# A change to a kernel

A Trainium2 kernel in raw Bass. Each change is traced through the code before it is run; then its result is given, and at the end why.

## The inputs

From the reference program:

~~~python
kernel_name = 'mk_metaformer_d2_conv_nchw1024_r4_eab985'
~~~

The reference program's inputs, by name, type and shape:

~~~text
x: float32 [4, 256, 24, 24]
L0_conv_global_token: float32 [1, 1, 64]
L0_conv_in_proj_w: float32 [256, 64]
L0_conv_conv_w: float32 [128, 4]
L0_conv_conv_b: float32 [128]
L0_conv_x_proj_w: float32 [36, 128]
L0_conv_dt_proj_w: float32 [128, 4]
L0_conv_dt_proj_b: float32 [128]
L0_conv_A_log: float32 [128, 16]
L0_conv_D: float32 [128]
L0_conv_out_proj_w: float32 [64, 128]
L0_ffn_router_w: float32 [8, 256]
L0_ffn_w_gate: float32 [8, 256, 512]
L0_ffn_w_up: float32 [8, 256, 512]
L0_ffn_w_down: float32 [8, 512, 256]
L0_ffn_sg: float32 [256, 512]
L0_ffn_su: float32 [256, 512]
L0_ffn_sd: float32 [512, 256]
L1_conv_global_token: float32 [1, 1, 64]
L1_conv_in_proj_w: float32 [256, 64]
L1_conv_conv_w: float32 [128, 4]
L1_conv_conv_b: float32 [128]
L1_conv_x_proj_w: float32 [36, 128]
L1_conv_dt_proj_w: float32 [128, 4]
L1_conv_dt_proj_b: float32 [128]
L1_conv_A_log: float32 [128, 16]
L1_conv_D: float32 [128]
L1_conv_out_proj_w: float32 [64, 128]
L1_ffn_router_w: float32 [8, 256]
L1_ffn_w1: float32 [8, 256, 1024]
L1_ffn_b1: float32 [8, 1024]
L1_ffn_w2: float32 [8, 1024, 256]
L1_ffn_b2: float32 [8, 256]
~~~

## The kernel

This version passes the check below. Parts that the changes do not touch are left out, as marked.

~~~python
from contextlib import ExitStack
import concourse.bass as bass
from concourse import mybir
F32 = mybir.dt.float32
I32 = mybir.dt.int32
U32 = mybir.dt.uint32
ALU = mybir.AluOpType
ACT = mybir.ActivationFunctionType
AX_X = mybir.AxisListType.X
P = 128
B, C, H, W = 4, 256, 24, 24
HW = H * W
TT = 96
ROWS = TT // W
TPB = HW // TT
NT = B * TPB
GT = 3
R = 2
DM, DI, DS, DC, DR = C // 4, 128, 16, 4, 4
LSEQ = HW * R * R + 1
BANK = 512
CPB = 5
NCH = B * CPB
TC = 462
PAD = DC - 1
LPAD = PAD + CPB * TC
CW = TC + PAD
NG, DG = 4, 32
NM, NS = 4, 4
ITEMS = NG * NM
REP_ROWS = 2 * NG + 2 * NM
# ... lines 32 to 47 left out
NE, TOPK = 8, (2, 1)
# ... lines 49 to 55 left out
CAP = -(-3 * B * HW // (2 * NE))
CT = 108
CTILES = CAP // CT
assert CTILES * CT == CAP and RTILES % 2 == 0 and STILES % 2 == 0 and B * HW % P == 0
assert NE * CAP + B * HW <= SLOTS0
assert R * DM == P and NS * DG == P and CPB * TC >= LSEQ and NG * DG == DI and NM * NS == DS and TC <= BANK
def memory(nc, ctx, phase, used):
    def sb(name, shape, dt=F32):
        return ctx.enter_context(nc.sbuf_tensor(f"{phase}_{name}", shape, dt))
    def ps(name, shape, dt=F32):
        return ctx.enter_context(nc.psum_tensor(f"{phase}_{name}", shape, dt))
    def sem(name):
# ... lines 68 to 84 stand in the diff
    NW = 13
    routed = g["xs"][B * HW:SLOTS0, :].rearrange("(n p r) c -> n p (r c)", p=P, r=4)
    def sync(sp):
# ... lines 88 to 113 stand in the diff
        pool.memset(g["sel"][:, :, :], 0.0).then_inc(pool_steps, 1)
        pool.wait_ge(pool_steps, 3)
        pool.affine_select(out=g["ident"][:, :], in_=g["ident"][:, :], compare_op=ALU.not_equal, fill=1.0,
                           base=0, pattern=[[-1, P]], channel_multiplier=1).then_inc(ident_ready, 1)
        for l in range(2):
            pool.memset(g["mamba"][l]["wz"][0:DM, :], 0.0).then_inc(wz_zeroed, 1)
        pool.memset(zero[:, :], 0.0).then_inc(zeroed, 1)
# ... lines 121 to 126 left out
    def tensor(pe, t):
        b, j = divmod(t, TPB)
        if t == 0:
# ... lines 130 to 178 stand in the diff
    def gpsimd_tile(pool, t):
        if t >= NB:
            pool.wait_ge(ready, t - NB + 1)
        for c in range(top):
            if t >= NB:
                pool.wait_ge(fetched[c][t % NB], 16 * (t // NB))
# ... lines 185 to 196 stand in the diff
        for c in range(top):
            last = c == top - 1
            dve.wait_ge(fetched[c][t % NB], times)
            if c:
                dve.wait_ge(part_ready, t + 1)
            dst = T[:, t, :] if last else part[:, t % NB, :]
            ins = nc.vector.scalar_tensor_tensor(out=dst, in0=rows[:, t % NB, c, :], scalar=g["share"][:, c, t:t + 1],
                                                 in1=src, op0=ALU.mult, op1=ALU.add)
            if not last:
                ins.then_inc(part_ready, 1)
                src = part[:, t % NB, :]
            elif not shared:
                ins.then_inc(ready, 1)
        if shared:
            ins.then_inc(summed, 1)
            dve.wait_ge(summed, t + 1)
            dve.wait_ge(s_fetched[t % NB], times)
# ... lines 214 to 329 stand in the diff
        T, m, sel = g["T"], g["mamba"][l], g["sel"]
        xs = sb("xs", [P, CW - 1])
# ... lines 332 to 335 left out
        rep = sb("rep", [P, 2 * REP_ROWS, TC])
        dbu, hc = sb("dbu", [P, 4, TC]), sb("hc", [P, HCD, TC])
        hcp, last = sb("hcp", [P, HCP, TC]), sb("last", [P, NP_, TC])
        carry = sb("carry", [P, ITEMS])
        y = sb("y", [P, (NCH + 1) * TC])
# ... lines 341 to 346 stand in the diff
        front_mm, front_act, front_dve, front_pool = sem("front_mm"), sem("front_act"), sem("front_dve"), sem("front_pool")
# ... lines 348 to 353 left out
        half_ready, vare_ready, rstd_ready = sem("half_ready"), sem("vare_ready"), sem("rstd_ready")
        MM_U, MM_Z, MM_DT, MM_BC, MMS = 1, 2, 3, 4, 4
# ... lines 356 to 361 stand in the diff
                return tile[:, k % UBUFS, :]
            return tile[:, bass.ds(eng.snap(k % UBUFS), 1), :]
        @block.sync
        def _(sp):
            def load_xs(k):
                for s in range(2):
                    src = g["seq"][bass.ds(k, 1), :, s:s + CW - 1].rearrange("o c n -> (o c) n")
# ... lines 369 to 375 left out
            def store_bc(k):
                rows = bc_scratch(k).rearrange("o w n -> (o w) n")
                sp.wait_ge(front_act, START + ACTS * k + A_BC)
                sp.dma_start(rows, bc[:, :]).then_inc(bc_stored, 16)
            def store_dt(k):
                sp.wait_ge(front_pool, START + k + 1)
                for q in range(NG):
                    rows = g["dt_rows"].rearrange("(d w q) n -> q d w n", w=2, q=NG)[q]
                    sp.dma_start(rows, dd[q * DG:(q + 1) * DG, :, :]).then_inc(dt_stored, 16)
            def replicate_bc(k):
                rows, row = bc_scratch(k), rep_row(k)
                sp.wait_ge(bc_stored, 16 * (k + 1))
                for s in range(NS):
                    src = rows.rearrange("o (s w) n -> s (o w n)", s=NS)[s:s + 1]
                    sp.dma_start(rep[s * DG:(s + 1) * DG, bass.ds(row + 2 * NG, 2 * NM), :].rearrange("p w n -> p (w n)"),
                                 src.broadcast_to([DG, 2 * NM * TC])).then_inc(rep_loaded, 16)
            def replicate_dt(k):
                row = rep_row(k)
                src = g["dt_rows"].rearrange("(d w) n -> d (w n)", d=DG)
                sp.wait_ge(dt_stored, 16 * NG * (k + 1))
# ... lines 396 to 412 stand in the diff
                replicas_before = sp.snap(replicas)
                items_before = START + ITEMS * k
# ... lines 415 to 424 left out
                store_bc(k + 2)
# ... lines 426 to 431 stand in the diff
                pe.sem_inc(s, START)
            def prep_u(k):
                pe.wait_ge(xs_loaded, 32 * (k + 1))
                pe.wait_ge(front_dve, START + DVES * k)
                nc.tensor.matmul(front[:, 0, 0:TC], m["wu"][:, 0, :], xs[:, 0:TC], start=True, stop=False)
                nc.tensor.matmul(front[:, 0, 0:TC], m["wu"][:, 1, :], xs[:, 2:2 + TC],
                                 start=False, stop=True).then_inc(front_mm, 1)
            def prep_z(k):
                nc.tensor.matmul(front[:, 1, 0:TC], m["wz"][:, :], xs[:, 2:2 + TC],
                                 start=True, stop=True).then_inc(front_mm, 1)
            def prep_dt(k):
                pe.wait_ge(front_act, START + ACTS * k + A_Z)
                nc.tensor.matmul(front[:, 0, 0:TC], m["wdt"][:, :], chunk_of(pe, u, k),
                                 start=True, stop=True).then_inc(front_mm, 1)
# ... lines 446 to 456 stand in the diff
                pe.wait_ge(y_ready, START + k)
                nc.tensor.matmul(ysum[:, 0:TC], m["diag"][:, :], chunk_of(pe, u, k), start=True, stop=False)
                for at, i in enumerate(SUM_ORDER):
                    end = at == ITEMS - 1
# ... lines 461 to 481 left out
                    mm = nc.tensor.matmul(out[:, q, :], yp[:, b % 2, q, j * TT:(j + 1) * TT], m["wout"][:, :],
                                          start=True, stop=True, skip_group_check=True)
# ... lines 484 to 489 left out
        def _(act):
# ... lines 491 to 499 left out
            def prep_silu(k):
                act.wait_ge(front_mm, START + MMS * k + MM_Z)
                act.wait_ge(y_ready, START + k - UBUFS + 1)
                nc.scalar.activation(out_of(u, k), front[:, 0, 0:TC], ACT.Silu, bias=conv_b).then_inc(front_act, 1)
                nc.scalar.activation(out_of(sz, k), front[:, 1, 0:TC], ACT.Silu).then_inc(front_act, 1)
# ... lines 505 to 511 left out
            def prep_one(k):
                act.wait_ge(front_act, START + ACTS * k + A_EXP)
                nc.scalar.activation(front[:, 0, 0:TC], ex[:, :], ACT.Copy, bias=1.0).then_inc(front_act, 1)
# ... lines 515 to 517 left out
            def prep_bc(k):
                act.wait_ge(front_mm, START + MMS * k + MM_BC)
# ... lines 520 to 531 stand in the diff
                    k = pair * 2 + par
                    act.wait_ge(rep_loaded, 16 * REPS * (k + 1))
                    for i in range(ITEMS):
                        free = i - STATE_GAP[i]
                        before = 0 if free >= 0 else 1
                        free %= ITEMS
# ... lines 538 to 555 left out
            for b in range(B):
# ... lines 557 to 559 left out
                for i in range(R):
                    src, dst = planes(b, i)
                    nc.scalar.activation(dst, src, ACT.Copy).then_inc(unshuffled, 1)
        @block.gpsimd
        def _(pool):
            for s in (dbu_ready, front_pool, hcp_ready):
                pool.sem_inc(s, START)
            at = pool.alloc_register(f"pool_row{l}")
            def prep(k):
                pool.wait_ge(front_dve, START + DVES * k + D_DT)
                if isinstance(k, int):
                    u_k = u[:, k % UBUFS, :]
                else:
# ... lines 573 to 579 stand in the diff
                    first = par * REP_ROWS
                    pool.wait_ge(rep_loaded, 16 * REPS * (k + 1))
                    def read_out(i):
                        n = ON_POOL.index(i)
                        pool.wait_ge(scan_done, START + ITEMS * k + i + 1)
# ... lines 585 to 587 left out
                    for i in range(ITEMS):
                        pool.wait_ge(scan_done, START + ITEMS * k + i - 3)
                        pool.tensor_tensor(dbu[:, i % 4, :], rep[:, first + NG + i // NM, :], rep[:, first + 2 * NG + i % NM, :],
                                           ALU.mult).then_inc(dbu_ready, 1)
                        if i == AT_DTU:
                            prep(k + 1)
                        if i - 3 in ON_POOL:
                            read_out(i - 3)
# ... lines 596 to 603 stand in the diff
                pool.tensor_tensor(g["rstd"][:, own], vare[:, own], mhalf[:, :], ALU.pow).then_inc(rstd_ready, 1)
        @block.vector
        def _(dve):
# ... lines 607 to 609 left out
            def prep_rr(k):
                dve.wait_ge(front_act, START + ACTS * k + A_ONE)
                nc.vector.scalar_tensor_tensor(out=rr[:, :], in0=front[:, 0, 0:TC], scalar=1.0, in1=ex[:, :],
                                               op0=ALU.subtract, op1=ALU.subtract).then_inc(front_dve, 1)
            def prep_dt(k):
                done = START + DVES * k
                dve.wait_ge(front_act, START + ACTS * k + A_LN)
                dve.wait_ge(front_dve, done + D_R)
                nc.vector.tensor_tensor(front[:, 1, 0:TC], front[:, 1, 0:TC], rr[:, :], ALU.subtract).then_inc(front_dve, 1)
                if not (isinstance(k, int) and k == 0):
# ... lines 620 to 628 stand in the diff
                own = y[:, k * TC:(k + 1) * TC] if isinstance(k, int) else y[:, bass.ds(k * TC, TC)]
                nc.vector.tensor_tensor(own, ysum[:, 0:TC], chunk_of(dve, sz, k + UBUFS - 1), ALU.mult).then_inc(y_ready, 1)
            nc.vector.memset(ysum[:, 0:TC], 0.0).then_inc(gate_zeroed, 1)
            nc.vector.memset(sz[:, UBUFS - 1, :], 0.0).then_inc(gate_zeroed, 1)
            dve.wait_ge(gate_zeroed, 2)
            with dve.Fori(0, B) as b:
# ... lines 635 to 691 left out
                    nc.vector.tensor_scalar(vare[:, own], g["mv"][:, own, 1], 1e-5, None, ALU.add).then_inc(vare_ready, 1)
def phase_route(nc, a, g, l, prefetch):
    top = TOPK[l]
    with ExitStack() as ctx:
        sb, ps, sem = memory(nc, ctx, f"route{l}", g["used"])
        T, ident = g["T"], g["ident"]
        mv, rstd = g["mv"], g["rstd"]
# ... lines 699 to 705 left out
        both, picked = sb("both", [TT, NE, NT]), sb("picked", [TT, NE, NT])
        before, ones = sb("before", [TT, TT]), sb("ones", [TT, TT])
# ... lines 708 to 710 left out
        tiles, ends, first = sb("tiles", [TT, NE]), sb("ends", [TT, NE]), sb("first", [TT, NE])
        slotf, kept = sb("slotf", [TT, 2, NT]), sb("kept", [TT, NT])
        token, base = sb("token", [TT, NT]), sb("base", [TT, NT])
        tile_id, passed, owner = sb("tile_id", [1, RTILES, NE]), sb("passed", [1, RTILES, NE]), sb("owner", [1, RTILES])
        dif, ee, den, prob = sb("dif", [TT, NT, NE]), sb("ee", [TT, NT, NE]), sb("den", [TT, NT]), sb("prob", [TT, NT])
        tp, lgp = ps("tp", [P, 2, BANK]), ps("lgp", [TT, B, BANK])
        rank_ps, tot_ps = ps("rank", [TT, BANK]), ps("tot_ps", [TT, BANK])
        top_steps = sem("top_steps")
        xn_ready, turned, xT_ready, scored = sem("xn_ready"), sem("turned"), sem("xT_ready"), sem("scored")
        consts, wr_loaded, one_ready, counted = sem("consts"), sem("wr_loaded"), sem("one_ready"), sem("counted")
        steps, exp_asked, exp_ready, slots_ready = sem("steps"), sem("exp_asked"), sem("exp_ready"), sem("slots_ready")
        straight = sem("straight")
        block = ctx.enter_context(nc.Block())
        @block.sync
        def _(sp):
            sp.dma_start(wr[:, :, :], a[f"L{l}_wrT"].rearrange("(k p) e -> p k e", p=P)).then_inc(wr_loaded, 16)
            prefetch(sp)
            if l == 0:
                for t in range(NT):
                    sp.wait_ge(xn_ready, t + 1)
                    sp.dma_start(g["xs"][t * TT:(t + 1) * TT, :], xn[:, t, :]).then_inc(straight, 16)
                sp.wait_ge(straight, 16 * NT)
# ... lines 733 to 772 left out
        def _(act):
            for t in range(NT):
                act.wait_ge(turned, t + 1)
                if t >= 2:
                    act.wait_ge(scored, t - 1)
                nc.scalar.activation(xT[:, t % 2, :], tp[:, t % 2, 0:2 * TT], ACT.Copy).then_inc(xT_ready, 1)
            act.wait_ge(exp_asked, 1)
            if l == 0:
                nc.scalar.activation(ee[:, :, 0], dif[:, :, 0], ACT.Exp).then_inc(exp_ready, 1)
            else:
                nc.scalar.activation(ee[:, :, :], dif[:, :, :], ACT.Exp).then_inc(exp_ready, 1)
# ... lines 784 to 872 left out
    sb, ps, sem = memory(nc, ctx, "weights0", g["used"])
# ... lines 874 to 877 left out
        for which, src in ((0, w_g), (1, w_u)):
# ... lines 879 to 890 left out
        sb, ps, sem = memory(nc, ctx, "experts0", g["used"])
        ident, wgu, wd = g["ident"], w["gu"], w["d"]
        xs, xT = sb("xs", [P, 2, C]), sb("xT", [P, 2, C])
        sg, h, hT, eo = sb("sg", [P, 2, F0]), sb("h", [P, 2, F0]), sb("hT", [P, 2, F0]), sb("eo", [P, 2, C])
        tp, gate, up = ps("tp", [P, BANK]), ps("gate", [P, 2, BANK]), ps("up", [P, 2, BANK])
        htp, down = ps("htp", [P, BANK]), ps("down", [P, 2, BANK])
        sent = sem("sent")
        x_loaded, stored = [sem("x_loaded0"), sem("x_loaded1")], [sem("stored0"), sem("stored1")]
        turned, xT_ready, gate_done, up_done = sem("turned"), sem("xT_ready"), sem("gate_done"), sem("up_done")
        sg_ready, h_ready, h_turned, hT_ready = sem("sg_ready"), sem("h_ready"), sem("h_turned"), sem("hT_ready")
        down_done, eo_ready = sem("down_done"), sem("eo_ready")
        block = ctx.enter_context(nc.Block())
# ... lines 903 to 906 left out
        def _(pool):
            scatter(nc, pool, g, TOPK[0], sent)
# ... lines 909 to 1048 left out
        def _(dve):
            dve.sem_inc(h_ready, START)
            with dve.Fori(0, TILES // 2) as i:
                for off in range(2):
                    n, par, _ = tile(i, off)
                    dve.wait_ge(sg_ready, n + 1)
                    dve.wait_ge(up_done, n + 1)
                    dve.wait_ge(h_turned, START + n - 1)
                    nc.vector.tensor_tensor(h[:, par, :], sg[:, par, :], up[:, par, :], ALU.mult).then_inc(h_ready, 1)
def weights1(nc, a, g, ctx):
    sb, ps, sem = memory(nc, ctx, "weights1", g["used"])
# ... lines 1060 to 1076 left out
        sb, ps, sem = memory(nc, ctx, "experts1", g["used"])
        ident = g["ident"]
        w1, w2, b1, b2, w_loaded, bias_loaded = (w[n] for n in ("1", "2", "b1", "b2", "loaded", "bias_loaded"))
        xs, xT = sb("xs", [CT, 2, CTILES, C]), sb("xT", [P, 2, 2, CAP])
        hT, eo = sb("hT", [P, FC1, CAP]), sb("eo", [CT, 2, CTILES, C])
        tp, hid, down = ps("tp", [P, 2, BANK]), ps("hid", [P, 2, BANK]), ps("down", [P, 2, BANK])
        sent = sem("sent")
        x_loaded, stored = ([sem(f"{n}{i}") for i in range(2)] for n in ("x_loaded", "stored"))
        turned, xT_ready, hid_done, hT_ready = sem("turned"), sem("xT_ready"), sem("hid_done"), sem("hT_ready")
        down_done, eo_ready = sem("down_done"), sem("eo_ready")
        block = ctx.enter_context(nc.Block())
# ... lines 1088 to 1142 left out
        def _(act):
            act.sem_inc(hT_ready, START)
            act.wait_ge(bias_loaded, 32)
            def body(e, par, m, last):
                act.wait_ge(down_done, START + CTILES * e)
                for f in range(FC1):
                    bias = b1[:, e, f:f + 1] if isinstance(e, int) else b1[:, bass.ds(e, 1), f:f + 1]
                    act.wait_ge(hid_done, FC1 * e + f + 1)
                    nc.scalar.activation(hT[:, f, :], hid[:, f % 2, 0:CAP], ACT.Gelu,
                                         bias=bias).then_inc(hT_ready, 1)
            every(act, body)
# ... lines 1154 to 1174 left out
        def _(pool):
            def body(e, par, m, last):
                rows = e * CAP if isinstance(e, int) else pool.snap(e * CAP)
                pool.wait_ge(eo_ready, START + CTILES * (e + 1))
                pool.dma_start(g["eo"][bass.ds(rows, CAP), :].rearrange("(i p) c -> p i c", p=CT),
                               eo[:, par, :, :]).then_inc(stored[par], 16)
            scatter(nc, pool, g, TOPK[1], sent)
            every(pool, body)
            for par in range(2):
                pool.wait_ge(stored[par], 16 * (NE // 2))
def phase_output(nc, a, g):
    with ExitStack() as ctx:
        sb, ps, sem = memory(nc, ctx, "output", g["used"])
        yc = sb("yc", [P, B * 2, HW])
        tp = ps("tp", [P, 4, BANK])
        turned, copied, stored = sem("turned"), sem("copied"), sem("stored")
        tiles = combined_tiles(nc, a, g, ctx, 1)
        block = ctx.enter_context(nc.Block())
        @block.gpsimd
        def _(pool):
            for t in range(NT):
                tiles["gpsimd_tile"](pool, t)
        @block.vector
        def _(dve):
            for t in range(NT):
                tiles["vector"](dve, t)
        @block.tensor
        def _(pe):
            for t in range(NT):
                pe.wait_ge(tiles["ready"], t + 1)
                if t >= 4:
                    pe.wait_ge(copied, t - 3)
                for k in range(2):
                    mm = nc.tensor.transpose(tp[:, t % 4, k * TT:(k + 1) * TT], g["T"][:, t, k * P:(k + 1) * P],
                                             g["ident"][0:TT, 0:TT])
                mm.then_inc(turned, 1)
        @block.scalar
        def _(act):
            for t in range(NT):
                b, j = divmod(t, TPB)
                act.wait_ge(turned, t + 1)
                nc.scalar.activation(yc[:, 2 * b:2 * b + 2, j * TT:(j + 1) * TT],
                                     tp[:, t % 4, 0:2 * TT].rearrange("p (k n) -> p k n", k=2), ACT.Copy).then_inc(copied, 1)
        @block.sync
        def _(sp):
            for b in range(B):
                sp.wait_ge(copied, TPB * (b + 1))
                sp.dma_start(a["out"][b].rearrange("(k p) h w -> p k (h w)", p=P),
                             yc[:, 2 * b:2 * b + 2, :]).then_inc(stored, 16)
            sp.wait_ge(stored, 16 * B)
def build(nc, a):
    with ExitStack() as ctx:
        sb, ps, sem = memory(nc, ctx, "all", [])
        g = {"used": [], "T": sb("T", [TT, NT, C]), "ident": sb("ident", [P, P]), "fold": sb("fold", [P, DG]),
             "sel": sb("sel", [P, NG, P]), "mamba": []}
        for l in range(2):
            g["mamba"].append({n: sb(f"m{l}_{n}", s) for n, s in (
                ("wu", [P, 2, DI]), ("wz", [P, DI]), ("wdt", [P, DI]), ("wbc", [P, 2 * DS]),
                ("wout", [P, DM]), ("vec", [P, 3]), ("diag", [P, DI]), ("acol", [P, ITEMS]))})
        g["seq"] = nc.dram_tensor("seq_scratch", (NCH + 3, DM, CW), F32, kind="Internal").ap()
        g["dt_rows"] = nc.dram_tensor("dt_rows", (2 * P, TC), F32, kind="Internal").ap()
        g["bc_rows"] = nc.dram_tensor("bc_rows", (2, 2 * DS, TC), F32, kind="Internal").ap()
        g["xs"] = nc.dram_tensor("slot_rows", (SLOTS0, C), F32, kind="Internal").ap()
        g["eo"] = nc.dram_tensor("expert_rows", (SLOTS0, C), F32, kind="Internal").ap()
        g["slot"] = sb("slot", [TT, 2, NT], I32)
        g["share"] = sb("share", [TT, 2, NT])
# ... lines 1241 to 1247 stand in the diff
                g["xn"] = ffn.enter_context(nc.sbuf_tensor(f"xn{l}", [TT, NT, C], F32))
                w, prefetch = weights(nc, a, g, ffn)
                phase_route(nc, a, g, l, prefetch)
                phase_experts(nc, a, g, w)
            if l == 0:
                nc.clear_and_free_semaphores(g["used"])
# ... lines 1254 to 1289 left out
~~~

## The check

Each version is built for the chip and then run in the instruction-level simulator with its race detector on. The run must end, and the outputs must be finite and agree with the reference within bounds. A version can fail by a data race, a semaphore race, a deadlock, NaN or inf, wrong values, a read of memory that it has not written, or a refusal by the build. The simulator fills memory that was never written with NaN and refuses most reads of bytes that still belong to an earlier tile.

## Change 1, to the kernel above

~~~diff
--- before.py
+++ after.py
@@ -68,17 +68,19 @@
         used.append(nc.alloc_semaphore(f"{phase}_{name}"))
         return used[-1]
     return sb, ps, sem
-def x_tiles(nc, a, g, ctx):
+def x_tiles(nc, a, g, ctx, room, tp, wp):
     sb, ps, sem = memory(nc, ctx, "setup", g["used"])
-    xc = sb("xc", [P, B * 2, HW])
-    raw = [{n: sb(f"raw{l}_{n}", s) for n, s in (
-        ("winT", [P, DI]), ("cw", [P, 2, DI]), ("alog", [P, ITEMS]),
-        ("wxT", [DR, DI]), ("wdtT", [DR, DI]))} for l in range(2)]
+    xc = room[:, 0:2 * B * HW].rearrange("p (k n) -> p k n", k=2 * B)
+    raw, at = [], 2 * B * HW
+    for l in range(2):
+        raw.append({"winT": room[:, at:at + DI],
+                    "cw": room[:, at + DI:at + 3 * DI].rearrange("p (k n) -> p k n", k=2),
+                    "wxT": room[0:DR, at + 3 * DI:at + 4 * DI], "wdtT": room[0:DR, at + 4 * DI:at + 5 * DI],
+                    "alog": room[:, at + 5 * DI:at + 5 * DI + ITEMS]})
+        at += 5 * DI + ITEMS
     zero = sb("zero", [P, 4 * C])
-    tp = ps("tp", [P, 4, BANK])
-    wp = ps("wp", [P, BANK])
     ready, zeroed, zero_stored = sem("t_copied"), sem("zeroed"), sem("zero_stored")
-    x_loaded, w_loaded = [sem(f"x_loaded{b}") for b in range(B)], sem("w_loaded")
+    x_loaded, w_loaded = [sem(f"x_loaded{b}") for b in range(B)], [sem(f"w_loaded{l}") for l in range(2)]
     ident_ready, x_turned = sem("ident_ready"), sem("x_turned")
     fold_multiplied, pool_steps, exp_ready, act_copied = sem("fold_multiplied"), sem("pool_steps"), sem("exp_ready"), sem("act_copied")
     wz_zeroed, sel_ready, vec_steps = sem("wz_zeroed"), sem("sel_ready"), sem("vec_steps")
@@ -88,26 +90,30 @@
         for b in range(B):
             sp.dma_start(xc[:, 2 * b:2 * b + 2, :],
                          a["x"][b].rearrange("(k p) h w -> p k (h w)", p=P)).then_inc(x_loaded[b], 16)
+    def sync_weights(sp, l):
         sp.wait_ge(wz_zeroed, 2)
-        for l in range(2):
-            w, m = raw[l], g["mamba"][l]
-            for s in range(2):
-                sp.dma_start(w["winT"][s * DM:(s + 1) * DM, :], a[f"L{l}_winT"][:, 0:DI]).then_inc(w_loaded, 16)
-                for pair in range(2):
-                    tap = a[f"L{l}_cwT"][2 * pair + s:2 * pair + s + 1, :].broadcast_to([DM, DI])
-                    sp.dma_start(w["cw"][s * DM:(s + 1) * DM, pair, :], tap).then_inc(w_loaded, 16)
-            sp.dma_start(m["wz"][DM:P, :], a[f"L{l}_winT"][:, DI:2 * DI]).then_inc(w_loaded, 16)
-            sp.dma_start(w["alog"][:, :], a[f"L{l}_alog"]).then_inc(w_loaded, 16)
-            sp.dma_start(w["wxT"][:, :], a[f"L{l}_xpw"][0:DR, :]).then_inc(w_loaded, 16)
-            sp.dma_start(w["wdtT"][:, :], a[f"L{l}_dtwT"]).then_inc(w_loaded, 16)
-            sp.dma_start(m["wbc"][:, :], a[f"L{l}_bcT"]).then_inc(w_loaded, 16)
-            sp.dma_start(m["wout"][:, :], a[f"L{l}_woT"]).then_inc(w_loaded, 16)
-            sp.dma_start(m["vec"][:, :], a[f"L{l}_vec"]).then_inc(w_loaded, 16)
-        sp.wait_ge(zeroed, 1)
+        w, m = raw[l], g["mamba"][l]
+        for s in range(2):
+            sp.dma_start(w["winT"][s * DM:(s + 1) * DM, :], a[f"L{l}_winT"][:, 0:DI]).then_inc(w_loaded[l], 16)
+            for pair in range(2):
+                tap = a[f"L{l}_cwT"][2 * pair + s:2 * pair + s + 1, :].broadcast_to([DM, DI])
+                sp.dma_start(w["cw"][s * DM:(s + 1) * DM, pair, :], tap).then_inc(w_loaded[l], 16)
+        sp.dma_start(m["wz"][DM:P, :], a[f"L{l}_winT"][:, DI:2 * DI]).then_inc(w_loaded[l], 16)
+        sp.dma_start(w["alog"], a[f"L{l}_alog"]).then_inc(w_loaded[l], 16)
+        sp.dma_start(w["wxT"], a[f"L{l}_xpw"][0:DR, :]).then_inc(w_loaded[l], 16)
+        sp.dma_start(w["wdtT"], a[f"L{l}_dtwT"]).then_inc(w_loaded[l], 16)
+        sp.dma_start(m["wbc"][:, :], a[f"L{l}_bcT"]).then_inc(w_loaded[l], 16)
+        sp.dma_start(m["wout"][:, :], a[f"L{l}_woT"]).then_inc(w_loaded[l], 16)
+        sp.dma_start(m["vec"][:, :], a[f"L{l}_vec"]).then_inc(w_loaded[l], 16)
+    def sync_zero(sp):
         for n in range(routed.shape[0]):
             sp.dma_start(routed[n], zero[:, :]).then_inc(zero_stored, 16)
-    def sync_end(sp):
         sp.wait_ge(zero_stored, 16 * routed.shape[0])
+    def room_free(sp):
+        sp.wait_ge(x_turned, NT)
+        sp.wait_ge(fold_multiplied, 2)
+        sp.wait_ge(exp_ready, 2)
+        sp.wait_ge(vec_steps, 8)
     def gpsimd(pool):
         pool.memset(g["ident"][:, :], 0.0).then_inc(pool_steps, 1)
         pool.memset(g["fold"][:, :], 0.0).then_inc(pool_steps, 1)
@@ -130,49 +136,53 @@
             pe.wait_ge(ident_ready, 1)
         if j == 0:
             pe.wait_ge(x_loaded[b], 16)
-        if t >= 4:
-            pe.wait_ge(ready, t - 3)
+        if t >= 3:
+            pe.wait_ge(ready, t - 2)
         for k in range(2):
-            mm = nc.tensor.transpose(tp[0:TT, t % 4, k * P:(k + 1) * P],
+            mm = nc.tensor.transpose(tp[0:TT, t % 3, k * P:(k + 1) * P],
                                      xc[:, 2 * b + k, j * TT:(j + 1) * TT], g["ident"][:, :])
         mm.then_inc(x_turned, 1)
-    def tensor_end(pe):
-        pe.wait_ge(w_loaded, 16 * 2 * NW)
-        for l in range(2):
-            if l == 1:
-                pe.wait_ge(act_copied, 1)
-            nc.tensor.matmul(wp[:, 0:DI], raw[l]["wxT"][:, :], raw[l]["wdtT"][:, :],
-                             start=True, stop=True).then_inc(fold_multiplied, 1)
-    def scalar_end(act):
-        act.wait_ge(w_loaded, 16 * 2 * NW)
-        for l in range(2):
-            nc.scalar.activation(g["mamba"][l]["acol"][:, :], raw[l]["alog"][:, :], ACT.Exp).then_inc(exp_ready, 1)
-            act.wait_ge(fold_multiplied, l + 1)
-            nc.scalar.activation(g["mamba"][l]["wdt"][:, :], wp[:, 0:DI], ACT.Copy).then_inc(act_copied, 1)
-    def scalar(act, t):
-        act.wait_ge(x_turned, t + 1)
-        nc.scalar.activation(g["T"][:, t, :], tp[0:TT, t % 4, 0:C], ACT.Copy).then_inc(ready, 1)
-    def vector_end(dve):
-        dve.wait_ge(w_loaded, 16 * 2 * NW)
-        for l in range(2):
-            m = g["mamba"][l]
-            nc.vector.tensor_scalar(m["diag"][:, :], g["ident"][:, :], m["vec"][:, 2:3], None, ALU.mult).then_inc(vec_steps, 1)
-            for pair in range(2):
-                nc.vector.tensor_tensor(m["wu"][:, pair, :], raw[l]["winT"][:, :], raw[l]["cw"][:, pair, :],
-                                        ALU.mult).then_inc(vec_steps, 1)
-            dve.wait_ge(exp_ready, l + 1)
-            nc.vector.tensor_scalar(m["acol"][:, :], m["acol"][:, :], -1.0, None, ALU.mult).then_inc(vec_steps, 1)
+    def tensor_weights(pe, l):
+        pe.wait_ge(w_loaded[l], 16 * NW)
+        if l == 1:
+            pe.wait_ge(act_copied, 1)
+        nc.tensor.matmul(wp[:, 0:DI], raw[l]["wxT"], raw[l]["wdtT"],
+                         start=True, stop=True).then_inc(fold_multiplied, 1)
+    def scalar_weights(act, l):
+        act.wait_ge(w_loaded[l], 16 * NW)
+        nc.scalar.activation(g["mamba"][l]["acol"][:, :], raw[l]["alog"], ACT.Exp).then_inc(exp_ready, 1)
+        act.wait_ge(fold_multiplied, l + 1)
+        nc.scalar.activation(g["mamba"][l]["wdt"][:, :], wp[:, 0:DI], ACT.Copy).then_inc(act_copied, 1)
+    def vector(dve, t):
+        dve.wait_ge(x_turned, t + 1)
+        nc.vector.tensor_copy(g["T"][:, t, :], tp[0:TT, t % 3, 0:C]).then_inc(ready, 1)
+    def vector_weights(dve, l):
+        dve.wait_ge(w_loaded[l], 16 * NW)
+        m = g["mamba"][l]
+        nc.vector.tensor_scalar(m["diag"][:, :], g["ident"][:, :], m["vec"][:, 2:3], None, ALU.mult).then_inc(vec_steps, 1)
+        for pair in range(2):
+            nc.vector.tensor_tensor(m["wu"][:, pair, :], raw[l]["winT"], raw[l]["cw"][:, pair, :],
+                                    ALU.mult).then_inc(vec_steps, 1)
+        dve.wait_ge(exp_ready, l + 1)
+        nc.vector.tensor_scalar(m["acol"][:, :], m["acol"][:, :], -1.0, None, ALU.mult).then_inc(vec_steps, 1)
     def nothing(*_):
         pass
-    return {"ready": ready, "sync": sync, "sync_end": sync_end, "gpsimd": gpsimd, "gpsimd_tile": nothing, "tensor": tensor,
-            "tensor_end": tensor_end, "scalar": scalar, "scalar_end": scalar_end, "vector": nothing, "vector_end": vector_end}
-def combined_tiles(nc, a, g, ctx, l):
+    return {"ready": ready, "sync": sync, "sync_weights": sync_weights, "sync_zero": sync_zero, "room_free": room_free,
+            "gpsimd": gpsimd, "gpsimd_tile": nothing, "tensor": tensor, "tensor_weights": tensor_weights, "scalar": nothing,
+            "scalar_weights": scalar_weights, "vector": vector, "vector_weights": vector_weights,
+            "zero": zero, "zeroed": zeroed, "act_copied": act_copied, "vec_steps": vec_steps}
+def combined_tiles(nc, a, g, ctx, l, room=None):
     top, shared = TOPK[l], l == 0
     NB = 4
     sb, ps, sem = memory(nc, ctx, f"combine{l}", g["used"])
     T = g["T"]
-    rows, srow = sb("rows", [TT, NB, top, C]), sb("srow", [TT, NB, C])
-    part = sb("part", [TT, NB, C])
+    if room is None:
+        rows, part = sb("rows", [TT, NB, top, C]), sb("part", [TT, NB, C])
+    else:
+        at = NB * top * C
+        rows = room[0:TT, 0:at].rearrange("p (n k c) -> p n k c", n=NB, k=top)
+        srow = room[0:TT, at:at + NB * C].rearrange("p (n c) -> p n c", n=NB)
+        part = room[0:TT, at + NB * C:at + 2 * NB * C].rearrange("p (n c) -> p n c", n=NB)
     fetched = [[sem(f"fetched{c}_{i}") for i in range(NB)] for c in range(top)]
     s_fetched = [sem(f"s_fetched{i}") for i in range(NB)]
     ready, part_ready, summed = sem("ready"), sem("part_ready"), sem("summed")
@@ -185,12 +195,16 @@
             at = g["slot"][:, c if shared else 1, t:t + 1]
             pool.indirect_dma_start(out=rows[:, t % NB, c, :], out_offset=None, in_=g["eo"][:, :],
                                     in_offset=bass.IndirectOffsetOnAxis(ap=at, axis=0)).then_inc(fetched[c][t % NB], 16)
-    def sync(sp):
-        if shared:
-            for t in range(NT):
-                if t >= NB:
-                    sp.wait_ge(ready, t - NB + 1)
-                sp.dma_start(srow[:, t % NB, :], g["eo"][t * TT:(t + 1) * TT, :]).then_inc(s_fetched[t % NB], 16)
+    def scalar(act, t):
+        first = range(NB) if t == 0 else range(t + NB - 1, t + NB)
+        for n in first:
+            if n >= NT:
+                continue
+            if n >= NB:
+                act.wait_ge(ready, n - NB + 1)
+            act.dma_start(srow[:, n % NB, :], g["eo"][n * TT:(n + 1) * TT, :]).then_inc(s_fetched[n % NB], 16)
+    def room_free(sp):
+        sp.wait_ge(ready, NT)
     def vector(dve, t):
         times = 16 * (t // NB + 1)
         src = T[:, t, :]
@@ -214,116 +228,8 @@
             nc.vector.tensor_tensor(T[:, t, :], T[:, t, :], srow[:, t % NB, :], ALU.add).then_inc(ready, 1)
     def nothing(*_):
         pass
-    return {"ready": ready, "sync": sync, "sync_end": nothing, "gpsimd": nothing, "gpsimd_tile": gpsimd_tile, "tensor": nothing,
-            "tensor_end": nothing, "scalar": nothing, "scalar_end": nothing, "vector": vector, "vector_end": nothing}
-def phase_sequence(nc, a, g, l):
-    with ExitStack() as ctx:
-        sb, ps, sem = memory(nc, ctx, f"seq{l}", g["used"])
-        T = g["T"]
-        tiles = x_tiles(nc, a, g, ctx) if l == 0 else combined_tiles(nc, a, g, ctx, 0)
-        ready = tiles["ready"]
-        stats, mv = sb("stats", [TT, NT, 6]), sb("mv", [TT, NT, 2])
-        vare, rstd, mhalf = sb("vare", [TT, NT]), sb("rstd", [TT, NT]), sb("mhalf", [TT, GT])
-        tn = sb("tn", [TT, 2 * GT, R * R, DM])
-        sq = sb("sq", [DM, B + 1, LPAD])
-        token = sb("token", [DM, 1])
-        tp = ps("tp", [P, 2, BANK])
-        stat_steps, vare_ready, half_ready, rstd_ready = sem("stat_steps"), sem("vare_ready"), sem("half_ready"), sem("rstd_ready")
-        tn_ready, turned, placed = sem("tn_ready"), sem("turned"), sem("placed")
-        padded, token_loaded, stored = sem("padded"), sem("token_loaded"), sem("stored")
-        LAG = 2 * GT - 1
-        block = ctx.enter_context(nc.Block())
-        @block.gpsimd
-        def _(pool):
-            tiles["gpsimd"](pool)
-            pool.memset(mhalf[:, :], -0.5).then_inc(half_ready, 1)
-            pool.memset(sq[:, 0:B, 0:PAD], 0.0).then_inc(padded, 1)
-            pool.memset(sq[:, 0:B, PAD + LSEQ:LPAD], 0.0).then_inc(padded, 1)
-            pool.memset(sq[:, B, 0:CW], 0.0).then_inc(padded, 1)
-            pool.wait_ge(token_loaded, 16)
-            pool.tensor_copy(sq[:, 0:B, PAD:PAD + 1], token[:, :].unsqueeze(1).broadcast_to([DM, B, 1])).then_inc(padded, 1)
-            pool.wait_ge(half_ready, 1)
-            def power(k):
-                own = slice(k * GT, (k + 1) * GT)
-                pool.wait_ge(vare_ready, k + 1)
-                pool.tensor_tensor(rstd[:, own], vare[:, own], mhalf[:, :], ALU.pow).then_inc(rstd_ready, 1)
-            for t in range(NT):
-                tiles["gpsimd_tile"](pool, t)
-                if t > GT and t % GT == 1:
-                    power(t // GT - 1)
-            power(NT // GT - 1)
-        @block.vector
-        def _(dve):
-            def statistics(t):
-                dve.wait_ge(ready, t + 1)
-                nc.vector.bn_stats(stats[:, t, :], T[:, t, :]).then_inc(stat_steps, 1)
-            def normalise(k):
-                dve.wait_ge(rstd_ready, k + 1)
-                for t in range(k * GT, (k + 1) * GT):
-                    if t >= 2 * GT:
-                        dve.wait_ge(turned, t - 2 * GT + 1)
-                    nc.vector.tensor_scalar(tn[:, t % (2 * GT), :, :], T[:, t, :].rearrange("p (c q) -> p q c", q=R * R), mv[:, t, 0:1], rstd[:, t:t + 1],
-                                            ALU.subtract, ALU.mult).then_inc(tn_ready, 1)
-            for k in range(NT // GT):
-                first, end = k * GT, (k + 1) * GT
-                for t in range(first, end):
-                    tiles["vector"](dve, t)
-                    if t > first:
-                        statistics(t - 1)
-                statistics(end - 1)
-                dve.wait_ge(stat_steps, end + first)
-                for t in range(first, end):
-                    nc.vector.bn_aggr(mv[:, t, :], stats[:, t, :]).then_inc(stat_steps, 1)
-                dve.wait_ge(stat_steps, 2 * end)
-                nc.vector.tensor_scalar(vare[:, first:end], mv[:, first:end, 1], 1e-6, None, ALU.add).then_inc(vare_ready, 1)
-                if k >= 1:
-                    normalise(k - 1)
-            normalise(NT // GT - 1)
-            tiles["vector_end"](dve)
-        @block.tensor
-        def _(pe):
-            for s in range(NT + LAG):
-                if s < NT:
-                    tiles["tensor"](pe, s)
-                t = s - LAG
-                if t >= 0:
-                    pe.wait_ge(tn_ready, t + 1)
-                    if t >= 2:
-                        pe.wait_ge(placed, 2 * (t - 1))
-                    for i in range(R):
-                        both = tn[:, t % (2 * GT), R * i:R * i + R, :].rearrange("p q c -> p (q c)")
-                        mm = nc.tensor.transpose(tp[:, t % 2, i * TT:(i + 1) * TT], both, g["ident"][0:TT, 0:TT])
-                    mm.then_inc(turned, 1)
-            tiles["tensor_end"](pe)
-        @block.scalar
-        def _(act):
-            for s in range(NT + LAG):
-                if s < NT:
-                    tiles["scalar"](act, s)
-                t = s - LAG
-                if t < 0:
-                    continue
-                b, j = divmod(t, TPB)
-                act.wait_ge(turned, t + 1)
-                at = PAD + 1 + j * TT * R * R
-                dst = sq[:, b, at:at + TT * R * R].rearrange("c (h i w q) -> c q i h w", h=ROWS, i=R, w=W, q=R)
-                for q in range(R):
-                    src = tp[q * DM:(q + 1) * DM, t % 2, 0:TT * R].rearrange("c (i h w) -> c i h w", i=R, h=ROWS)
-                    nc.scalar.activation(dst[:, q], src, ACT.Copy).then_inc(placed, 1)
-            tiles["scalar_end"](act)
-        @block.sync
-        def _(sp):
-            sp.dma_start(token[:, :], a[f"L{l}_token"]).then_inc(token_loaded, 16)
-            tiles["sync"](sp)
-            sp.wait_ge(padded, 4)
-            for k in range(NCH, NCH + 3):
-                sp.dma_start(g["seq"][k], sq[:, B, 0:CW]).then_inc(stored, 16)
-            for b in range(B):
-                sp.wait_ge(placed, 2 * TPB * (b + 1))
-                for c in range(CPB):
-                    sp.dma_start(g["seq"][CPB * b + c], sq[:, b, c * TC:c * TC + CW]).then_inc(stored, 16)
-            sp.wait_ge(stored, 16 * (NCH + 3))
-            tiles["sync_end"](sp)
+    return {"ready": ready, "gpsimd": nothing, "gpsimd_tile": gpsimd_tile, "tensor": nothing, "scalar": scalar,
+            "vector": vector, "room_free": room_free}
 def phase_mamba(nc, a, g, l):
     with ExitStack() as ctx:
         sb, ps, sem = memory(nc, ctx, f"mamba{l}", g["used"])
@@ -341,6 +247,11 @@
         yp = rep[:, REP_ROWS:2 * REP_ROWS, :].rearrange("p r n -> p (r n)")[:, 0:2 * R * R * HW].rearrange(
             "p (b q n) -> p b q n", b=2, q=R * R)
         stats, vare, mhalf = sb("stats", [TT, NT, 6]), sb("vare", [TT, NT]), sb("mhalf", [TT, GT])
+        smv, srstd = sb("smv", [TT, NT, 2]), sb("srstd", [TT, NT])
+        tn = sb("tn", [TT, 2 * GT, R * R, DM])
+        token = sb("token", [DM, 1])
+        room = rep[:, REP_ROWS:2 * REP_ROWS, :].rearrange("p r n -> p (r n)")
+        sq = y[0:DM, 0:B * LPAD].rearrange("c (b n) -> c b n", b=B)
         state = ps("state", [P, BANKS, BANK])
         ysum, front = ps("ysum", [P, BANK]), ps("front", [P, 2, BANK])
         xs_loaded, rep_loaded, bc_stored, dt_stored = sem("xs_loaded"), sem("rep_loaded"), sem("bc_stored"), sem("dt_stored")
@@ -356,6 +267,16 @@
         A_U, A_Z, A_ABS, A_RELU, A_EXP, A_ONE, A_BC, A_LN, ACTS = 1, 2, 3, 4, 5, 6, 7, 8, 8
         D_R, D_LR, D_DT, DVES = 1, 2, 3, 3
         REPS = 2 * NS
+        turn = state[:, 0:2, :]
+        tiles = x_tiles(nc, a, g, ctx, room, state[:, 2:5, :], ysum) if l == 0 else combined_tiles(nc, a, g, ctx, 0, room)
+        ready = tiles["ready"]
+        sstat_steps, svare_ready, srstd_ready = sem("sstat_steps"), sem("svare_ready"), sem("srstd_ready")
+        tn_ready, turned, placed = sem("tn_ready"), sem("turned"), sem("placed")
+        padded, token_loaded = sem("padded"), sem("token_loaded")
+        seq_stored, seq_rest = [sem(f"seq_stored{k}") for k in range(3)], sem("seq_rest")
+        LAG = 2 * GT - 1
+        RESTS = NCH - 3 + (3 if l == 0 else 0)
+        AT_W, AT_U0, AT_DT0, AT_U1, AT_DT1, AT_RR0, AT_DTU0 = ((7, 11, 14, 16, 19, 5, 19), (99, 10, 10, 14, 14, 4, 17))[l]
         block = ctx.enter_context(nc.Block())
         def chunk_of(eng, tile, k):
             if isinstance(k, int):
@@ -396,17 +317,48 @@
                 for s in range(NS):
                     sp.dma_start(rep[s * DG:(s + 1) * DG, bass.ds(row, 2 * NG), :].rearrange("p w n -> p (w n)"),
                                  src).then_inc(rep_loaded, 16)
+            def store_seq(b, c):
+                k = b * CPB + c
+                sp.wait_ge(placed, 2 * (b * TPB + min(c + 2, TPB)))
+                sp.dma_start(g["seq"][k], sq[:, b, c * TC:c * TC + CW]).then_inc(seq_stored[k] if k < 3 else seq_rest, 16)
+            sp.dma_start(token[:, :], a[f"L{l}_token"]).then_inc(token_loaded, 16)
+            if l == 0:
+                tiles["sync"](sp)
+                tiles["sync_weights"](sp, 0)
+                sp.wait_ge(tiles["zeroed"], 1)
+                for k in range(NCH, NCH + 3):
+                    sp.dma_start(g["seq"][k], tiles["zero"][0:DM, 0:CW]).then_inc(seq_rest, 16)
             replicas = sp.alloc_register(f"replicas{l}")
+            sp.wait_ge(padded, 3)
+            store_seq(0, 0)
+            sp.wait_ge(seq_stored[0], 16)
             load_xs(0)
+            store_seq(0, 1)
+            store_seq(0, 2)
+            sp.wait_ge(seq_stored[1], 16)
             sp.wait_ge(front_mm, START + MM_Z)
             load_xs(1)
+            if l == 0:
+                tiles["sync_weights"](sp, 1)
+            for c in range(3, CPB):
+                store_seq(0, c)
             store_bc(0)
             replicate_bc(0)
+            for c in range(CPB - 2):
+                store_seq(1, c)
             store_dt(0)
+            for c in range(CPB - 2, CPB):
+                store_seq(1, c)
             replicate_dt(0)
+            sp.wait_ge(seq_stored[2], 16)
             sp.wait_ge(front_mm, START + MMS + MM_Z)
             load_xs(2)
             store_bc(1)
+            for b in range(2, B):
+                for c in range(CPB):
+                    store_seq(b, c)
+            sp.wait_ge(seq_rest, 16 * RESTS)
+            tiles["room_free"](sp)
             with sp.Fori(0, NCH) as k:
                 sp.reg_mul(replicas, k, 16 * REPS)
                 sp.reg_add(replicas, replicas, 16 * REPS)
@@ -426,6 +378,8 @@
             sp.wait_ge(rep_loaded, 16 * REPS * (NCH + 1))
             sp.wait_ge(bc_stored, 16 * (NCH + 2))
             sp.wait_ge(xs_loaded, 32 * (NCH + 3))
+            if l == 0:
+                tiles["sync_zero"](sp)
         @block.tensor
         def _(pe):
             for s in (front_mm, hc_summed, hcp_summed, projected):
@@ -446,11 +400,36 @@
             def prep_bc(k):
                 nc.tensor.matmul(front[0:2 * DS, 1, 0:TC], m["wbc"][:, :], chunk_of(pe, u, k),
                                  start=True, stop=True).then_inc(front_mm, 1)
-            for k in range(2):
-                prep_u(k)
-                prep_z(k)
-                prep_dt(k)
-                prep_bc(k)
+            for s in range(NT + LAG):
+                if s < NT:
+                    tiles["tensor"](pe, s)
+                if s == AT_W:
+                    tiles["tensor_weights"](pe, 0)
+                t = s - LAG
+                if t >= 0:
+                    pe.wait_ge(tn_ready, t + 1)
+                    if t >= 2:
+                        pe.wait_ge(placed, 2 * (t - 1))
+                    for i in range(R):
+                        both = tn[:, t % (2 * GT), R * i:R * i + R, :].rearrange("p q c -> p (q c)")
+                        mm = nc.tensor.transpose(turn[:, t % 2, i * TT:(i + 1) * TT], both, g["ident"][0:TT, 0:TT])
+                    mm.then_inc(turned, 1)
+                if s == AT_U0:
+                    if l == 0:
+                        pe.wait_ge(tiles["vec_steps"], 4)
+                    prep_u(0)
+                    prep_z(0)
+                if s == AT_DT0:
+                    prep_dt(0)
+                    prep_bc(0)
+                if s == AT_U1:
+                    prep_u(1)
+                    prep_z(1)
+                if s == AT_DT1:
+                    prep_dt(1)
+                    prep_bc(1)
+            if l == 0:
+                tiles["tensor_weights"](pe, 1)
             with pe.Fori(0, NCH) as k:
                 prep_u(k + 2)
                 prep_z(k + 2)
@@ -520,12 +499,35 @@
                 if not (isinstance(k, int) and k == 0):
                     act.wait_ge(bc_stored, 16 * k)
                 nc.scalar.activation(bc[:, :], front[0:2 * DS, 1, 0:TC], ACT.Copy).then_inc(front_act, 1)
-            for k in range(2):
-                prep_silu(k)
+            def prep_rest(k):
                 prep_exp(k)
                 prep_one(k)
                 prep_bc(k)
                 prep_ln(k)
+            for s in range(NT + LAG):
+                if s < NT:
+                    tiles["scalar"](act, s)
+                if s == AT_W:
+                    tiles["scalar_weights"](act, 0)
+                t = s - LAG
+                if t >= 0:
+                    b, j = divmod(t, TPB)
+                    act.wait_ge(turned, t + 1)
+                    to = PAD + 1 + j * TT * R * R
+                    dst = sq[:, b, to:to + TT * R * R].rearrange("c (h i w q) -> c q i h w", h=ROWS, i=R, w=W, q=R)
+                    for q in range(R):
+                        src = turn[q * DM:(q + 1) * DM, t % 2, 0:TT * R].rearrange("c (i h w) -> c i h w", i=R, h=ROWS)
+                        nc.scalar.activation(dst[:, q], src, ACT.Copy).then_inc(placed, 1)
+                if s == AT_U0:
+                    prep_silu(0)
+                if s == AT_DT0:
+                    prep_rest(0)
+                if s == AT_U1:
+                    prep_silu(1)
+                if s == AT_DT1:
+                    prep_rest(1)
+            if l == 0:
+                tiles["scalar_weights"](act, 1)
             nc.scalar.preload_act_table_set("exp_and_others")
             with act.Fori(0, NCH // 2) as pair:
                 for par in range(2):
@@ -573,7 +575,24 @@
                     pool.reg_add(at, pool.snap(k % UBUFS), 0)
                     u_k = u[:, bass.ds(pool.snap(at), 1), :]
                 pool.tensor_tensor(dd[:, 1, :], dd[:, 0, :], u_k, ALU.mult).then_inc(front_pool, 1)
-            prep(0)
+            tiles["gpsimd"](pool)
+            pool.memset(mhalf[:, :], -0.5).then_inc(half_ready, 1)
+            pool.memset(sq[:, :, 0:PAD], 0.0).then_inc(padded, 1)
+            pool.memset(sq[:, :, PAD + LSEQ:LPAD], 0.0).then_inc(padded, 1)
+            pool.wait_ge(token_loaded, 16)
+            pool.tensor_copy(sq[:, :, PAD:PAD + 1], token[:, :].unsqueeze(1).broadcast_to([DM, B, 1])).then_inc(padded, 1)
+            pool.wait_ge(half_ready, 1)
+            def power(k):
+                own = slice(k * GT, (k + 1) * GT)
+                pool.wait_ge(svare_ready, k + 1)
+                pool.tensor_tensor(srstd[:, own], vare[:, own], mhalf[:, :], ALU.pow).then_inc(srstd_ready, 1)
+            for t in range(NT):
+                tiles["gpsimd_tile"](pool, t)
+                if t > GT and t % GT == 1:
+                    power(t // GT - 1)
+                if t == AT_DTU0:
+                    prep(0)
+            power(NT // GT - 1)
             with pool.Fori(0, NCH // 2) as pair:
                 for par in range(2):
                     k = pair * 2 + par
@@ -596,8 +615,6 @@
                     for i in ON_POOL:
                         if i + 3 >= ITEMS:
                             read_out(i)
-            pool.memset(mhalf[:, :], -0.5).then_inc(half_ready, 1)
-            pool.wait_ge(half_ready, 1)
             for k in range(NT // GT):
                 own = slice(k * GT, (k + 1) * GT)
                 pool.wait_ge(vare_ready, k + 1)
@@ -620,9 +637,44 @@
                     dve.wait_ge(dt_stored, 16 * NG * k)
                 dve.wait_ge(front_dve, done + D_LR)
                 nc.vector.tensor_tensor(dd[:, 0, :], front[:, 1, 0:TC], rx[:, :], ALU.add).then_inc(front_dve, 1)
-            for k in range(2):
-                prep_rr(k)
-                prep_dt(k)
+            def statistics(t):
+                dve.wait_ge(ready, t + 1)
+                nc.vector.bn_stats(stats[:, t, :], T[:, t, :]).then_inc(sstat_steps, 1)
+            def normalise(k):
+                dve.wait_ge(srstd_ready, k + 1)
+                for t in range(k * GT, (k + 1) * GT):
+                    if t >= 2 * GT:
+                        dve.wait_ge(turned, t - 2 * GT + 1)
+                    nc.vector.tensor_scalar(tn[:, t % (2 * GT), :, :], T[:, t, :].rearrange("p (c q) -> p q c", q=R * R), smv[:, t, 0:1], srstd[:, t:t + 1],
+                                            ALU.subtract, ALU.mult).then_inc(tn_ready, 1)
+            for k in range(NT // GT):
+                first, end = k * GT, (k + 1) * GT
+                for t in range(first, end):
+                    tiles["vector"](dve, t)
+                    if t > first:
+                        statistics(t - 1)
+                statistics(end - 1)
+                dve.wait_ge(sstat_steps, end + first)
+                for t in range(first, end):
+                    nc.vector.bn_aggr(smv[:, t, :], stats[:, t, :]).then_inc(sstat_steps, 1)
+                dve.wait_ge(sstat_steps, 2 * end)
+                nc.vector.tensor_scalar(vare[:, first:end], smv[:, first:end, 1], 1e-6, None, ALU.add).then_inc(svare_ready, 1)
+                if k == AT_RR0:
+                    prep_rr(0)
+                    prep_dt(0)
+                if k >= 1:
+                    normalise(k - 1)
+                if l == 0 and k == 2:
+                    tiles["vector_weights"](dve, 0)
+            normalise(NT // GT - 1)
+            prep_rr(1)
+            prep_dt(1)
+            if l == 0:
+                tiles["vector_weights"](dve, 1)
+                dve.wait_ge(tiles["act_copied"], 2)
+            for k in range(3):
+                dve.wait_ge(seq_stored[k], 16)
+            dve.wait_ge(seq_rest, 16 * RESTS)
             def gate(k):
                 dve.wait_ge(hc_summed, START + ND * k)
                 dve.wait_ge(hcp_summed, START + NP_ * k)
@@ -1241,7 +1293,6 @@
         g["mv"], g["rstd"] = sb("mv", [TT, NT, 2]), sb("rstd", [TT, NT])
         g["owner"] = sb("owner", [1, STILES + RTILES], I32)
         for l in range(2):
-            phase_sequence(nc, a, g, l)
             phase_mamba(nc, a, g, l)
             with ExitStack() as ffn:
                 weights, phase_experts = ((weights0, phase_experts0), (weights1, phase_experts1))[l]
~~~

### Trace

1. Hunks in order.
- `x_tiles`: `xc` and `raw` become views of `room`; `tp` and `wp` are passed in; `w_loaded` becomes one semaphore per layer.
- `sync` is split into `sync`, `sync_weights` and `sync_zero`; `room_free` is new.
- The x transposes rotate over 3 banks instead of 4; the copy into `T` moves from ScalarE to VectorE.
- The weight work becomes per-layer functions.
- `combined_tiles`: `rows`, `srow` and `part` become views of `room` when it is given; the `srow` loads move to the ACT queue.
- `phase_sequence` is removed and its body interleaved into `phase_mamba`: `sq` in `y`, `room` in the second half of `rep`, `turn` in `state[:, 0:2]`, x turns in `state[:, 2:5]`, `wp` in `ysum`.
- SP, PE, ACT, Pool and DVE prologues change, placed by `AT_W, AT_U0, AT_DT0, AT_U1, AT_DT1, AT_RR0, AT_DTU0`.
- `build` drops the `phase_sequence` call.

2. Do the views fit? `room` is `REP_ROWS*TC` = 16·462 = 7392 floats. For l=0 it needs 2·4·576 = 4608, plus 2·(5·128+16) = 1312, so 5920. For l=1 it needs 4·2·256 + 2·1024 = 4096. `sq` needs 4·2313 = 9252 of the 21·462 = 9702 in `y`. All are inside.

3. Does the output phase break on `srow`, now unset with `room is None`? `phase_output` passes l=1, so `shared` is False, and it calls only `gpsimd_tile` and `vector`. The line using `srow` in `vector` is under `if shared:`, and the new `scalar` is not called there. Closed.

4. Are chunks stored before they are filled? `store_seq` waits `placed` for `2*(b*TPB + min(c + 2, TPB))`. Tile j fills columns 4+384j to 388+384j. Chunk 0 ends at 465, inside two tiles (772). Chunk 1 ends at 927, inside three (1156). Chunk 2 ends at 1389, inside four (1540). Chunk 3 ends at 1851, inside five (1924). Chunk 4 takes all six. The counts are enough, and pads are covered by `padded` at 3.

5. Reuse of `y`, `room` and `ysum`. DVE waits for `seq_stored[k]` and `seq_rest` at `16 * RESTS` before the gates write `y`. RESTS is 17+3 for l=0 and 17 for l=1, matching the stores sent to that semaphore. `room_free` waits for all 24 x turns, both folds, both exps and 8 vec steps before SP enters the loop that refills `rep`. DVE waits `act_copied` 2 before clearing `ysum`. These are ordered.

6. The three-bank rotation. `tensor(t)` waits `ready` at t-2, which is the copy of tile t-3, the previous owner of that bank. Closed.

7. The interleaving for l=0 uses `(7, 11, 14, 16, 19, 5, 19)`. First trips: PE at s=0..4 issues x turns 0..4. At s=5 it issues turn 5, then waits `tn_ready` 1. DVE k=0 takes tiles 0..2, k=1 takes 3..5, and `normalise(0)` follows. Pool supplies `power(0)` at t=4. Progress is possible.

8. At s=7 PE waits `w_loaded[0]`, issued by SP early, and folds; ACT does its exp and copy at s=7. DVE does `vector_weights(0)` at k=2, needing `exp_ready` 1. DVE k=2 needs turns 6..8. PE at s=8 needs `tn_ready` 4, given by `normalise(1)` at k=2, before `vector_weights(0)`, and turn 8 is issued before that wait. At s=11 PE waits `vec_steps` 4. DVE reaches those steps without needing a turn beyond 8. Closed.

9. At s=11 `prep_u(0)` waits `xs_loaded` 32; that follows `placed` 4 from ACT at s=6. `front_dve` at START + 0 is the primed level. At s=14 `prep_dt(0)` needs `front_act` START + A_Z, from ACT `prep_silu(0)` at s=11. Before it, t=9 needs `tn_ready` 10, from `normalise(3)` at DVE k=4, which needs turns 12..14, already issued at s=12..14. Progress holds.

10. At s=16 PE issues `tiles["tensor"](pe, 16)`, turns t=11 (inside `normalise(3)`), then meets `if s == AT_U1: prep_u(1)`. That has `pe.wait_ge(front_dve, START + DVES * k)`, here START + 3. Which instructions supply those three? DVE's `prep_rr(0)` gives one and `prep_dt(0)` gives the rest, since Pool's own wait, `START + DVES * k + D_DT` with D_DT = 3, counts the same way.

11. Where does DVE run `prep_rr(0)` and `prep_dt(0)`? Under `if k == AT_RR0`, k = 5, after that trip's `tiles["vector"](dve, t)` for t = 15, 16, 17. For t = 17 this is `dve.wait_ge(x_turned, t + 1)`, so `x_turned` 18. The eighteenth increment is the transpose of `tensor(17)`, issued by PE at s=17.

12. Could PE reach s=17 past the wait? Its stream is in program order: the wait in `prep_u(1)` at s=16 stands before every s=17 instruction. The reorder TensorE has is only the pull-ahead of LDWEIGHTS, by the Trainium skill's TensorE page; matmuls stay in order, and a sequencer wait is not skipped. DVE's queue is strict FIFO too. No other line increments `x_turned` or supplies `front_dve`'s remaining steps. So PE waits for DVE's `prep_dt(0)`, DVE waits for PE's turn 17: a cycle.

13. Does SP or ACT offer a way out? ACT finishes `prep_rest(0)` at s=14 and then needs later `turned` values. SP needs `front_pool` for `store_dt(0)`, itself behind DVE's `prep_dt(0)`. Neither feeds the cycle.

14. l=1 with `(99, 10, 10, 14, 14, 4, 17)`: PE has no x turns, so DVE k=4 reaches `prep_rr(0)` without PE beyond s=10. That layer is free of the cycle, but it comes later.

15. Space totals cannot be formed from the printed lines; no build fault shows. The forecast is a hang in the first layer's prologue, on every schedule: PE at s=16 on `front_dve`, DVE at k=5 on `x_turned` 18, before any output is formed.

Verdict before the run: it deadlocks (chance of passing: 4 in 100).

### Result

The version deadlocked.

~~~text
DeadlockException: Deadlock detected!
simulate(): machine quiescent with 33 timeline(s) still parked — deadlock:
  core 0 I-121: parked on SemWait { wait: SyncWait { sync_type: semaphore, id: 107, ant_name: Some("mamba0_front_pool"), wait_mode: sem_ge_imm, wait_value: Some(17), wait_reg: None }, receive_overhead_ns: 0 }
  core 0 I-1285: parked on SemWait { wait: SyncWait { sync_type: semaphore, id: 146, ant_name: Some("mamba0_svare_ready"), wait_mode: sem_ge_imm, wait_value: Some(6), wait_reg: None }, receive_overhead_ns: 35 }
  core 0 I-1708: parked on SemWait { wait: SyncWait { sync_type: semaphore, id: 137, ant_name: Some("setup_x_turned"), wait_mode: sem_ge_imm, wait_value: Some(18), wait_reg: None }, receive_overhead_ns: 7 }
[cut]
~~~

## Trying a fix

Steps 10 to 12 found it: I-1708 is DVE waiting for `setup_x_turned` 18, so PE's turn 17 is missing. I-121, `mamba0_front_pool` 17, fits `store_dt(0)`; I-1285 is Pool on `svare_ready` 6. `prep_u(1)` must follow `tensor(17)`; lowering `AT_RR0` would precede `normalise(3)`, which ACT's s=14 needs.

~~~diff
--- before.py
+++ after.py
@@ -277,5 +277,5 @@
         LAG = 2 * GT - 1
         RESTS = NCH - 3 + (3 if l == 0 else 0)
-        AT_W, AT_U0, AT_DT0, AT_U1, AT_DT1, AT_RR0, AT_DTU0 = ((7, 11, 14, 16, 19, 5, 19), (99, 10, 10, 14, 14, 4, 17))[l]
+        AT_W, AT_U0, AT_DT0, AT_U1, AT_DT1, AT_RR0, AT_DTU0 = ((7, 11, 14, 17, 19, 5, 19), (99, 10, 10, 14, 14, 4, 17))[l]
         block = ctx.enter_context(nc.Block())
         def chunk_of(eng, tile, k):
~~~

At s=17 PE issues turn 17 first. Its next wait, `tn_ready` 13, is met by `normalise(4)` in DVE's k=5, after `prep_rr(0)` and `prep_dt(0)`, whose ACT inputs come from s=14. Those also give `front_dve` START + 3. ACT moves its `prep_silu(1)` with the same constant, still ahead of `AT_DT1` = 19. No count or space changes. The remaining risk is a hidden wait in the left-out bodies of `prep_exp` and `prep_ln`, or a race that the hang hid. Chance of passing: 82 in 100.

The patched version failed with a data race.

~~~text
RaceCondition: Single-core race (core 0)
WRITE(mamba0_state) without proper synchronization with prior op READ(mamba0_state) which is Activation instruction #63, but this WRITE is only synchronized with Activation instructions through #62.
Prior Instruction I-898 : ACT Activation wait:S[mamba0_turned]>=23 out=[dt.float32@mamba0_y_set+8479:[[9702, 64], [48, 2], [96, 4], [2, 24]]] in=[dt.float32@mamba0_state_set:[[2560, 64], [1, 192]], 0, 1, 0] func=ActivationFunctionType.Copy  update:S[mamba0_placed]++1
Current Instruction I-931 : ACT Activation wait:S[mamba0_hc_ready]>=R[Activation_tmp_928] out=[dt.float32@mamba0_state_set:[[2560, 128], [1, 462]]] in=[dt.float32@mamba0_rep_set:[[14784, 128], [1, 462]], 0, dt.float32@all_m0_acol_set+1:[[16, 128], [1, 1]], 0] func=ActivationFunctionType.Exp  update:S[mamba0_decay_ready]++1
~~~

### A second try, on top of the first

The first fault is gone: the prologue now ends, and a race that the hang hid shows. I-898 is ACT's `placed` copy after `turned` 23, so tile t = 22; it reads bank 0 through `turn[:, t % 2]`. I-931 is the loop's Exp writing that bank of `state`. ACT's ordering covers its instruction 62, not 63. PE's last wait before turn 23 is `placed` 2*(23 - 1) = 44, the copies of tiles 0 to 21, so tiles 22 and 23 are uncounted. SP stores wait for 48, but the replicas that admit k = 0 were issued before them. The line `turn = state[:, 0:2, :]` set it off. A repair must make ACT wait for all 2*NT copies, or drain explicitly, before its loop; every later `state` write follows from there.

~~~diff
--- before.py
+++ after.py
@@ -529,4 +529,5 @@
             if l == 0:
                 tiles["scalar_weights"](act, 1)
+            act.wait_ge(placed, 2 * NT)
             nc.scalar.preload_act_table_set("exp_and_others")
             with act.Fori(0, NCH // 2) as pair:
~~~

All 48 `placed` increments come from ACT copies issued before the new wait, so it cannot hang, and it covers banks 0 and 1 in both layers. Banks 2 to 4 are ordered through `tn_ready` and `turned`, and `ysum` through `act_copied`. It adds no semaphore or space. What remains is a further race in left-out loop lines, or in the second layer, which no run has reached yet; that weighs moderately. Chance of passing: 77 in 100.

The patched version passed the check.

The last run confirms both edits together: with `AT_U1` = 17 the prologue ends, and with the wait for all 2*NT `placed` counts the race is gone, in both layers. The patched version was not run on a chip. The fault is cured. The second try said that the wait must come before ACT's loop, which is too strict: it could also stand just before the first Exp into `state`. That every later write of `state` follows from there rests on loop lines that are left out; the passing run agrees with it. The interleaving stays.

## Why change 1 failed

The deciding rule for the hang is program order on each engine: an instruction that another engine needs must not stand behind a wait which that engine has yet to satisfy. Before the change `phase_sequence` issued all its transposes and copies in its own block, and the chunk preparations came in the next one.

The race has its own rule. Queue order on ACT was not accepted as completion: a write over bytes that an earlier ACT instruction reads needs a semaphore chain that counts that read, or an explicit drain. PE's bank rotation counts each copy only when a later transpose reuses the bank, so the four copies of tiles 22 and 23 have no such successor. The end of the old block covered them before.

A chip would hang on the first fault too (not run): the Trainium skill's page on debugging hangs lists unsatisfiable semaphore waits as a cause. For the race, no run shows what a chip would do.

The trace in hindsight. The forecast of a deadlock was right, and steps 10 to 12 decided it and hold. The first message confirms the DVE half. Its value 17 for `store_dt(0)` gives START = 16, so PE's wait in `prep_u(1)` is for 19; no printed line of the message shows that wait.

Step 13 is incomplete: after `turned` 12 arrives, ACT's next wait is `prep_silu(1)` on `front_mm`, at START + 6, and Pool's wait on `svare_ready` 6 goes unmentioned. It also passes over `prep_exp` and `prep_ln`, whose lines are left out.

Step 5 checks the reuse of `y`, `room` and `ysum` but not of `state`, where `turn` now lies, so the second fault was not named. Step 6 follows only the rotation among the x turns, not what writes those banks afterwards. The patched version passed, which agrees with step 14 on the second layer and with the orders that step 5 did check.

To carry over. When two phases are interleaved by hand-chosen trip numbers, check for each moved wait that every increment it needs can be reached by the other engine without an instruction that stands later in the waiting engine's own stream. Where a rotating buffer becomes a view of a tensor with a later use, check also that something counts the last reads of the rotation, even when the next writer is the same engine.
